# First batch's context transpose and key projection moved into the self-attention stage, with query-split and arena buffers relocated

A Trainium2 kernel in raw Bass, reviewed for correctness before it was run.

## The reference

~~~python
import numpy as np
import jax
import jax.numpy as jnp
def _softmax(x, axis=-1):
    return jax.nn.softmax(x, axis=axis)
def _gelu(x):
    return jax.nn.gelu(x, approximate=True)
def _silu(x):
    return jax.nn.silu(x)
def _sigmoid(x):
    return jax.nn.sigmoid(x)
def _layernorm(x, axis=-1, eps=1e-05):
    m = jnp.mean(x, axis=axis, keepdims=True)
    v = jnp.var(x, axis=axis, keepdims=True)
    return (x - m) / jnp.sqrt(v + eps)
def _scatter_add(tgt, idx, src, axis=0):
    return tgt.at[idx].add(src)
def _segment_sum(src, seg, n):
    return jax.ops.segment_sum(src, seg, n)
kernel_name = 'mk_decoder_postln_d1_seqx_r8_32297d'
def setup_inputs(seed: int=0):
    np.random.seed(seed)
    _w = jnp.asarray
    def _rec_inputs():
        import jax
        import jax.numpy as jnp
        _rk = jax.random.key(seed)
        x = 7.22e-05 + 1 * jax.random.normal(jax.random.fold_in(_rk, 1), (32, 56, 128), jnp.float32)
        _lenS = 56 - jax.random.randint(jax.random.fold_in(_rk, 7), (32,), 0, max(1, 56 // 4) + 1, jnp.int32)
        _lenS2 = 1500 - jax.random.randint(jax.random.fold_in(_rk, 8), (32,), 0, max(1, 1500 // 4) + 1, jnp.int32)
        _ctx_768P = jax.random.normal(jax.random.fold_in(_rk, 11), (32, 16, 96), jnp.float32)
        _ctx_768c = jax.random.dirichlet(jax.random.fold_in(_rk, 511), 0.3 * jnp.ones((16,), jnp.float32), (32, 1500))
        _ctx_768t = jnp.einsum('bsk,bkd->bsd', _ctx_768c, _ctx_768P)
        _ctx_768t = _ctx_768t * jax.lax.rsqrt(jnp.mean(jnp.square(_ctx_768t)) + 1e-12) * 0.953939
        ctx_768 = -0.000191848 + 0.999787 * (_ctx_768t + 0.3 * jax.random.normal(jax.random.fold_in(_rk, 611), (32, 1500, 96), jnp.float32))
        return (x, ctx_768)
    x, ctx_768 = _rec_inputs()
    def _L0_attn_setup():
        import jax, jax.numpy as jnp
        import numpy as np
        B, S, D = (4, 256, 128)
        key = jax.random.key(seed)
        k1, k2, k3, k4 = jax.random.split(key, 4)
        x = jax.random.normal(k1, (B, S, D), dtype=jnp.float32)
        scale = 1.0 / np.sqrt(D)
        wq = jax.random.uniform(k2, (D, D), dtype=jnp.float32, minval=-scale, maxval=scale)
        wk = jax.random.uniform(k3, (D, D), dtype=jnp.float32, minval=-scale, maxval=scale)
        wv = jax.random.uniform(k4, (D, D), dtype=jnp.float32, minval=-scale, maxval=scale)
        return {'x': x, 'wq': wq, 'wk': wk, 'wv': wv}
    _L0_attn_all = _L0_attn_setup()
    _L0_attn_in = {k: v for k, v in _L0_attn_all.items() if k in ('wq', 'wk', 'wv')}
    del _L0_attn_all
    def _L0_xattn_setup():
        import jax, jax.numpy as jnp
        import numpy as np
        NUM_HEADS = 16
        CLAMP = 10000.0
        key = jax.random.key(seed)
        ks = jax.random.split(key, 8)
        B, Nq, Nkv, Cq, Ckv = (4, 256, 256, 128, 96)
        s_q = 1.0 / np.sqrt(Cq)
        s_kv = 1.0 / np.sqrt(Ckv)
        return {'query': jax.random.normal(ks[0], (B, Nq, Cq), jnp.float32), 'key_value': jax.random.normal(ks[1], (B, Nkv, Ckv), jnp.float32), 'Wq': jax.random.normal(ks[2], (Cq, Cq), jnp.float32) * s_q, 'bq': jnp.zeros((Cq,), jnp.float32), 'Wk': jax.random.normal(ks[3], (Ckv, Cq), jnp.float32) * s_kv, 'bk': jnp.zeros((Cq,), jnp.float32), 'Wv': jax.random.normal(ks[4], (Ckv, Cq), jnp.float32) * s_kv, 'bv': jnp.zeros((Cq,), jnp.float32), 'Wo': jax.random.normal(ks[5], (Cq, Cq), jnp.float32) * s_q, 'bo': jnp.zeros((Cq,), jnp.float32)}
    _L0_xattn_all = _L0_xattn_setup()
    _L0_xattn_in = {k: v for k, v in _L0_xattn_all.items() if k in ('Wq', 'bq', 'Wk', 'bk', 'Wv', 'bv', 'Wo', 'bo')}
    del _L0_xattn_all
    def _L0_ffn_setup():
        import jax, jax.numpy as jnp
        import numpy as np
        import math
        EMBED_DIM = 128
        FFN_DIM = 512
        N_EXPERTS = 8
        TOP_K = 2
        CAP_FACTOR = 1.25
        key = jax.random.key(seed)
        k0, k1, k2, k3 = jax.random.split(key, 4)
        B, S = (4, 256)
        x = jax.random.normal(k0, (B, S, EMBED_DIM), dtype=jnp.float32)
        Wr = jax.random.normal(k1, (EMBED_DIM, N_EXPERTS), dtype=jnp.float32) * 0.02
        W1 = jax.random.normal(k2, (N_EXPERTS, EMBED_DIM, FFN_DIM), dtype=jnp.float32) * 0.02
        W2 = jax.random.normal(k3, (N_EXPERTS, FFN_DIM, EMBED_DIM), dtype=jnp.float32) * 0.02
        return {'x': x, 'Wr': Wr, 'W1': W1, 'W2': W2}
    _L0_ffn_all = _L0_ffn_setup()
    _L0_ffn_in = {k: v for k, v in _L0_ffn_all.items() if k in ('Wr', 'W1', 'W2')}
    del _L0_ffn_all
    return {'x': x, 'ctx_768': ctx_768, 'L0_attn_wq': _L0_attn_in['wq'], 'L0_attn_wk': _L0_attn_in['wk'], 'L0_attn_wv': _L0_attn_in['wv'], 'L0_xattn_Wq': _L0_xattn_in['Wq'], 'L0_xattn_bq': _L0_xattn_in['bq'], 'L0_xattn_Wk': _L0_xattn_in['Wk'], 'L0_xattn_bk': _L0_xattn_in['bk'], 'L0_xattn_Wv': _L0_xattn_in['Wv'], 'L0_xattn_bv': _L0_xattn_in['bv'], 'L0_xattn_Wo': _L0_xattn_in['Wo'], 'L0_xattn_bo': _L0_xattn_in['bo'], 'L0_ffn_Wr': _L0_ffn_in['Wr'], 'L0_ffn_W1': _L0_ffn_in['W1'], 'L0_ffn_W2': _L0_ffn_in['W2']}
def reference(x, ctx_768, L0_attn_wq, L0_attn_wk, L0_attn_wv, L0_xattn_Wq, L0_xattn_bq, L0_xattn_Wk, L0_xattn_bk, L0_xattn_Wv, L0_xattn_bv, L0_xattn_Wo, L0_xattn_bo, L0_ffn_Wr, L0_ffn_W1, L0_ffn_W2):
    import jax
    import jax.numpy as jnp
    def _L0_attn_ref(x, wq, wk, wv):
        import jax, jax.numpy as jnp
        import numpy as np
        B, S, D = (4, 256, 128)
        d = wq.shape[0]
        q = x @ wq.T
        k = x @ wk.T
        v = x @ wv.T
        scores = jnp.einsum('bqd,bkd->bqk', q, k) / np.sqrt(float(d))
        a = jax.nn.softmax(scores, axis=-2)
        a = jnp.triu(a)
        attn = jnp.swapaxes(a, -2, -1) @ v
        return attn
    def _L0_xattn_ref(query, key_value, Wq, bq, Wk, bk, Wv, bv, Wo, bo):
        import jax, jax.numpy as jnp
        import numpy as np
        NUM_HEADS = 16
        CLAMP = 10000.0
        B, Nq, Cq = query.shape
        Nkv = key_value.shape[1]
        H = NUM_HEADS
        D = Cq // H
        scale = D ** (-0.5)
        q = (query @ Wq + bq).reshape(B, Nq, H, D).transpose(0, 2, 1, 3)
        k = (key_value @ Wk + bk).reshape(B, Nkv, H, D).transpose(0, 2, 1, 3)
        v = (key_value @ Wv + bv).reshape(B, Nkv, H, D).transpose(0, 2, 1, 3)
        attn = jnp.einsum('bhqd,bhkd->bhqk', q, k) * scale
        attn = jnp.clip(attn, -CLAMP, CLAMP)
        attn = jax.nn.softmax(attn, axis=-1)
        attn = jnp.where(jnp.any(jnp.isnan(attn)), jnp.asarray(1.0 / Nkv, attn.dtype), attn)
        x = jnp.einsum('bhqk,bhkd->bqhd', attn, v).reshape(B, Nq, Cq)
        return x @ Wo + bo
    def _L0_ffn_ref(x, Wr, W1, W2):
        import jax, jax.numpy as jnp
        import numpy as np
        import math
        EMBED_DIM = 128
        FFN_DIM = 512
        N_EXPERTS = 8
        TOP_K = 2
        CAP_FACTOR = 1.25
        B, S, D = x.shape
        t = B * S
        xf = x.reshape(t, D)
        probs = jax.nn.softmax(xf.astype(jnp.float32) @ Wr, axis=-1)
        topk_probs, topk_experts = jax.lax.top_k(probs, TOP_K)
        cap = max(math.ceil(t * TOP_K * CAP_FACTOR / N_EXPERTS), 1)
        y = jnp.zeros_like(xf)
        for e in range(N_EXPERTS):
            mask = topk_experts == e
            gate = jnp.sum(jnp.where(mask, topk_probs, 0.0), axis=-1)
            has = jnp.any(mask, axis=-1)
            g_masked = jnp.where(has, gate, -jnp.inf)
            vals, idx = jax.lax.top_k(g_masked, cap)
            g = jnp.where(jnp.isfinite(vals), vals, 0.0)
            xe = xf[idx]
            h = jax.nn.relu(xe @ W1[e]) @ W2[e]
            y = y.at[idx].add(g[:, None] * h)
        return y.reshape(B, S, D)
    x = _layernorm(x + _L0_attn_ref(x, L0_attn_wq, L0_attn_wk, L0_attn_wv), axis=-1)
    x = _layernorm(x + _L0_xattn_ref(x, ctx_768, L0_xattn_Wq, L0_xattn_bq, L0_xattn_Wk, L0_xattn_bk, L0_xattn_Wv, L0_xattn_bv, L0_xattn_Wo, L0_xattn_bo), axis=-1)
    x = _layernorm(x + _L0_ffn_ref(x, L0_ffn_Wr, L0_ffn_W1, L0_ffn_W2), axis=-1)
    return x
_drawn_inputs = setup_inputs
def setup_inputs(seed=0):
    import zlib
    import numpy as np
    out = dict(_drawn_inputs(seed))
    spreads = {'L0_xattn_bq': (0.0, 0.355),
     'L0_xattn_bk': (0.0, 0.8),
     'L0_xattn_bv': (0.0, 0.1),
     'L0_xattn_bo': (0.0, 0.1)}
    factors = {'L0_attn_wq': 2.86,
     'L0_attn_wk': 2.812,
     'L0_ffn_Wr': 3.915,
     'L0_ffn_W1': 4.146,
     'L0_ffn_W2': 3.473}
    for name, (base, spread) in spreads.items():
        noise = np.random.default_rng([zlib.crc32(name.encode()), seed]).standard_normal(out[name].shape)
        drawn = base * np.exp(spread * noise) if base else spread * noise
        out[name] = jnp.asarray(drawn.astype(out[name].dtype))
    for name, factor in factors.items():
        out[name] = (out[name] * factor).astype(out[name].dtype)
    return out
~~~

## The kernel before

This version passed the check below.

Parts that the change does not touch are left out, as marked.

~~~python
import math
from collections import namedtuple
from itertools import islice
from contextlib import ExitStack
import concourse.bass as bass
from concourse import mybir
F32 = mybir.dt.float32
F32R = mybir.dt.float32r
I32 = mybir.dt.int32
ALU = mybir.AluOpType
ACT = mybir.ActivationFunctionType
AX = mybir.AxisListType
B, S, D = 32, 56, 128
NK, DC = 1500, 96
H, DH = 16, 8
NE, FF, TOPK = 8, 512, 2
CAP = max(math.ceil(B * S * TOPK * 1.25 / NE), 1)
EPS, CLAMP = 1e-5, 10000.0
TT = 2 * S
NT = B // 2
QT = 4
NQ = NT // QT
QC = QT * TT
CK = 125
NC = NK // CK
KB = 500
NB = NK // KB
G2 = H // 2
UNITS = NE * NQ
ROUNDS = 7 + 23 + 2
EARLY, BETWEEN = 10, 42
V_SLOTS = (9, 10, 11)
SLOTS = 4
FC = FF // 128
NEG = -3.0e38
HQ = H * S
RG = HQ // 128
HG = H // 4
AP_ = RG * NB
SUM = 0
V3, V1 = 3 * DH + 1, DH + 1
VC = 4 * (V3 + V1)
PLAIN = 9000.0
ARENA = 19700
PRIME = 4
Quad = namedtuple("Quad", "xq xT u v s e aT nm rs ri y stats mv ve rstd pad")
def decoder_kernel(nc, gate_rows, x, ctx_in, wq, wk, wv, xWq, xbq, xWk, xbk, xWv, xbv, xWo, xbo, Wr, W1, W2, out):
    stack = ExitStack()
    def sb(name, shape, dt=F32):
        return stack.enter_context(nc.sbuf_tensor(name, shape, dt))
    def sem(name):
        return stack.enter_context(nc.semaphore(name))
    with stack:
        psum = stack.enter_context(nc.psum_tensor("psum", [128, 8, 512], F32))
# ... lines 55 to 104 left out
        start = used[0]
        def quad_buffers(first, second):
            a, b = lambda *shape: at(*shape, place=first), lambda *shape: at(*shape, place=second)
            used[0] = len_of[id(first)]
            big = dict(xq=a(TT, QT, D), xT=a(128, QC), u=a(128, QC), v=a(TT, QT, D), s=a(TT, QT, TT), e=a(TT, QT, TT))
            len_of[id(first)], used[0] = used[0], len_of[id(second)] if second is not first else used[0]
            small = dict(aT=b(TT, QT, TT), nm=b(TT, QT), rs=b(TT, QT), ri=b(TT, QT), y=b(TT, QT, D),
                         stats=b(TT, QT, 6), mv=b(TT, QT, 2), ve=b(TT, QT), rstd=b(TT, QT), pad=b(1, 1))
            len_of[id(second)] = used[0]
            return Quad(**big, **small)
        outputs_place = OS_all[:].rearrange("p s n -> p (s n)")
        queries_place = arena[:, 0:start]
        rest_place = arena[:, start:ARENA]
        len_of = {id(outputs_place): 0, id(queries_place): 0, id(rest_place): 0}
        quads1 = [quad_buffers(p, r) for p, r in ((rest_place, rest_place), (outputs_place, outputs_place),
                                                  (queries_place, queries_place), (outputs_place, queries_place))]
        after1 = start + len_of[id(rest_place)]
        used[0] = start
        quads3 = [Quad(*[None] * 10, y=at(TT, QT, D), stats=at(TT, QT, 6), mv=at(TT, QT, 2),
                       ve=at(TT, QT), rstd=at(TT, QT), pad=at(1, 1)) for _ in range(NQ)]
        gates = [at(128, NQ, QC) for _ in range(2)]
        used[0] = 0
        results = at(128, UNITS // 2, QC, place=outputs_place)
        y_sum = Qt_all[:].rearrange("p (q n) -> p q n", q=NQ)
        x_hi = K_hi[:].rearrange("p a k -> p (a k)")[:, 0:B * S]
        x_lo = Q_bd[:].rearrange("p a h q -> p (a h q)")
        used[0] = 0
        expert_place = K_st[:].rearrange("p a g k -> p (a g k)")
        h_hi, h_lo = [[at(128, FC, QC, place=expert_place) for _ in range(2)] for _ in range(2)]
        w1_hi, w1_lo = [[at(128, FF, place=expert_place) for _ in range(2)] for _ in range(2)]
        w2_hi, w2_lo = [[at(128, FC, 128, place=expert_place) for _ in range(2)] for _ in range(2)]
        Q_hi = K_hi[:].rearrange("p a k -> p (a k)")[:, 0:B * S]
        Q_lo = Q_bd[:].rearrange("p a h q -> p (a h q)")
        used[0] = start
        P2 = [at(CK, HQ) for _ in range(2)]
        K_lo = at(128, NK)
        O_sb = at(128, SLOTS * S)
        R_sb = at(128, SLOTS * S)
        mx = at(128, RG, NB)
        used[0] = max(used[0], after1)
        C2 = at(CK, NC, DC)
        ctxT2 = at(DC + 1, 2, NK)
        V2 = [at(CK, NC, VC) for _ in range(2)]
        m2x = at(128, RG)
        m_high = at(128, RG)
        m_low = at(128, RG)
        chk = at(128, 1)
        chk_sum = at(128, 1)
        bad = at(128, 2)
        used[0] = start
        C = at(CK, NC, DC)
        ctxT = at(DC + 1, NK)
        KT = at(128, NK)
        V = at(CK, NC, 128)
        Qbd = at(128, H, S)
        Sc = at(TT, NK)
        P = at(TT, NK)
        PT = at(CK, NC, TT)
        Om = at(TT, 128)
        OT = at(128, 2, S)
# ... lines 165 to 185 left out
        G = at(128, TT)
# ... lines 187 to 216 left out
        W_ = [sem(f"w_{p}") for p in range(2)]
        G_ = [sem(f"g_{p}") for p in range(2)]
        g_out, out_done = sem("g_out"), sem("out_done")
        F = {n: sem("f_" + n) for n in ("cTp", "cT", "kp", "k", "khi", "klo", "vp", "v", "qa", "qs", "ap", "am", "mx", "ab", "m", "mTp", "mr",
                                        "bp", "e", "pv", "o", "rp", "r", "os", "chk", "ready", "clear", "bad", "sum", "flag")}
        X_ = [sem(f"x_{n}") for n in range(NQ)]
        D_ = {n: sem("d_" + n) for n in ("c", "khi0", "khi1", "klo0", "klo1", "mrow", "q")}
# ... lines 224 to 246 left out
        def _(sp):
            for t, src in ((w_sb["wq"], wq), (w_sb["wk"], wk), (w_sb["wv"], wv), (w_sb["xWq"], xWq), (w_sb["xWo"], xWo)):
                sp.dma_start(t[:], src).then_inc(weights, 16)
            sp.dma_start(bq_col[:], xbq.rearrange("(p a) -> p a", a=1)).then_inc(weights, 16)
            sp.dma_start(WkA[0:DC, :], xWk).then_inc(weights, 16)
            sp.dma_start(WkA[DC:DC + 1, :], xbk.rearrange("(a p) -> a p", a=1)).then_inc(weights, 16)
            sp.dma_start(WvA[0:DC, :], xWv).then_inc(weights, 16)
            sp.dma_start(WvA[DC:DC + 1, :], xbv.rearrange("(a p) -> a p", a=1)).then_inc(weights, 16)
            sp.dma_start(bo_row[:], xbo.rearrange("(a p) -> a p", a=1)).then_inc(weights, 16)
            sp.dma_start(Wr_sb[:], Wr).then_inc(weights, 16)
# ... lines 257 to 259 left out
            for n in range(NQ):
                sp.dma_start(quads1[n].xq, xv[n]).then_inc(X_[n], 16)
            cv = ctx_in.rearrange("b (p c) d -> b p c d", c=NC)
            def load_context(b):
                sp.dma_start(C2, cv[bass.ds(b, 1), :, :, :].rearrange("a p c d -> (a p) c d")).then_inc(D_["c"], 16)
            load_context(0)
            sp.wait_ge(S1["split"], NQ + PRIME)
            for q, part in enumerate((Q_hi, Q_lo, Q_hi)):
                for g in range(HG):
                    sp.dma_start(Qs_all[32 * q:32 * q + 32, g, :], part[32 * g:32 * g + 32, :].bitcast(F32)).then_inc(D_["q"], 16)
            def period(b, par, half):
                if has(b, 1):
                    sp.wait_ge(F["klo"], (b + 2) * NB + PRIME)
                    if not isinstance(b, int) or b >= 1:
                        sp.wait_ge(F["bp"], b * NC + PRIME)
                    for q, part in ((2, K_lo), (0, K_hi[:, 1 - par]), (1, K_hi[:, 1 - par])):
                        for g in range(HG):
                            sp.dma_start(K_st[32 * q:32 * q + 32, 1 - par, g, :].bitcast(F32), part[32 * g:32 * g + 32, :].bitcast(F32))\
                              .then_inc(D_[f"{'klo' if q == 2 else 'khi'}{1 - par}"], 16)
                if has(b, 3):
                    sp.wait_ge(F["cTp"], (b + 3) * NB + PRIME)
                    load_context(b + 3)
                if has(b, 1):
                    sp.wait_ge(F["mr"], b + 2 + PRIME)
                    last_row = Q_st[DC:DC + 1, 1 - par].rearrange("a g h q -> a (g h q)")
                    for j in range(RG):
                        sp.dma_start(last_row[:, 128 * j:128 * j + 128].bitcast(F32), max_row[j:j + 1, :].bitcast(F32)).then_inc(D_["mrow"], 16)
            periods(sp, period)
            sp.wait_ge(F["flag"], 1 + PRIME)
            clamped = sp.value_load(flag_int[0:1, 0:1], min_val=0, max_val=1)
            with sp.If(clamped > 0), sp.Fori(0, B) as i:
                sp.wait_ge(S2["cTp"], i + PRIME)
                sp.dma_start(C[:], cv[bass.ds(i, 1), :, :, :].rearrange("a p c d -> (a p) c d")).then_inc(S2["c"], 16)
            def load_weights(e, p):
# ... lines 294 to 308 left out
                    load_weights(NE - 3 + e, (NE - 3 + e) % 2)
            ov = out.rearrange("(n t b) s d -> n (b s) t d", t=QT, b=2)
            for n in range(NQ):
                sp.wait_ge(S4["xn"], n + 1 + PRIME)
                sp.dma_start(ov[n], x2_all[:, QT * n:QT * n + QT, :]).then_inc(out_done, 16)
            sp.wait_ge(out_done, 16 * NQ)
        @block.gpsimd
        def _(pool):
            g = nc.gpsimd
            n = [0]
            def step(ins):
                n[0] += 1
                ins.then_inc(pool_step, 1)
                pool.wait_ge(pool_step, n[0])
            def keep(t, pattern, base, mult, op=ALU.is_ge, fill=0.0):
                step(g.affine_select(out=t, in_=t, pattern=pattern, compare_op=op, fill=fill, base=base,
                                     channel_multiplier=mult))
            for t, v in ((ident, 0.0), (perm, 0.0)):
                step(g.memset(t[:], v))
            keep(ident[:], [[-1, 128]], 0, 1, ALU.not_equal, 1.0)
            for s in range(SLOTS - 1):
                step(g.tensor_copy(perm[:, s, :].rearrange("p (g c) -> p g c", c=32)[:, :, 1 + DH * s:1 + DH * s + DH],
                                   ident[:, 0:96].rearrange("p (g c) -> p g c", c=24)[:, :, DH * s:DH * s + DH]))
            g.tensor_copy(perm[:, 3, :].rearrange("p (g c) -> p g c", c=32)[:, :, 1:V1],
                          ident[:, 96:128].rearrange("p (g c) -> p g c", c=DH)).then_inc(consts, 1)
            for t, v in ((other_batch, 0.0), (causal, 1.0), (head_rows, 1.0), (pair_rows, 1.0), (fold_q, 0.0),
                         (expert_rows, 1.0), (before_rows, 1.0), (ones, 1.0), (minus_half, -0.5), (zrow, 0.0),
# ... lines 336 to 358 left out
            for g4 in range(4):
                keep(sum_row[:], [[0, 1]], -SUM - 32 * g4, 1, ALU.not_equal, 1.0)
            for a3 in range(3):
                step(g.tensor_copy(four_heads[32 * a3:32 * a3 + 32, :], head_rows[32 * a3:32 * a3 + 32, 4 * a3:4 * a3 + 4]))
            pool.sem_inc(consts, 1)
            for par in range(2):
                step(g.memset(V2[par][:, :, 0:4 * V3].rearrange("p c (m r) -> p c m r", r=V3)[:, :, :, SUM], 1.0))
                step(g.memset(V2[par][:, :, 4 * V3:VC].rearrange("p c (m r) -> p c m r", r=V1)[:, :, :, SUM], 1.0))
            step(g.memset(ctxT2[DC:DC + 1], 1.0))
            step(g.memset(K_st[DC:DC + 1].rearrange("p a g k -> p (a g k)").bitcast(F32), 1.0))
            pool.sem_inc(F["ready"], 1)
            for n, q in enumerate(quads1):
                pool.wait_ge(S1["ve"], n + 1 + PRIME)
                g.tensor_tensor(q.rstd, q.ve, minus_half[0:TT], ALU.pow).then_inc(S1["rstd"], 1)
            pool.wait_ge(S1["q"], NQ + PRIME)
            pool.wait_ge(D_["q"], 16 * 3 * HG)
            def period(b, par, half):
                if has(b, 2):
                    if not isinstance(b, int) or b >= 0:
                        pool.wait_ge(F["ap"], (b + 1) * AP_ + PRIME)
                    g.tensor_tensor(Q_bd[:, par], Qt_all[:, bass.ds((b + 2) * S, S)].unsqueeze(1).to_broadcast([128, H, S]),
                                    head_rows[:].unsqueeze(2).to_broadcast([128, H, S]), ALU.mult).then_inc(F["qa"], 1)
                if has(b, 1):
                    if not isinstance(b, int) or b >= 1:
                        pool.wait_ge(F["bp"], b * NC + PRIME)
                    g.tensor_tensor(Q_st[0:DC, 1 - par], Qs_all[:, :, bass.ds((b + 1) * S, S)].unsqueeze(2).to_broadcast([DC, HG, 4, S]),
                                    four_heads[:].unsqueeze(1).unsqueeze(3).to_broadcast([DC, HG, 4, S]), ALU.mult).then_inc(F["qs"], 1)
                if has(b, 2):
                    for n in range(NB):
                        pool.wait_ge(F["khi"], b * NB + (2 * NB + n + 1) + PRIME)
                        low = K_lo[:, n * KB:n * KB + KB]
                        g.tensor_tensor(low.bitcast(F32R), low, K_hi[:, par, n * KB:n * KB + KB].bitcast(F32), ALU.subtract).then_inc(F["klo"], 1)
            periods(pool, period)
            pool.wait_ge(F["flag"], 1 + PRIME)
            for n, q in enumerate(quads3):
                pool.wait_ge(S3["ve"], n + 1 + PRIME)
                g.tensor_tensor(q.rstd, q.ve, minus_half[0:TT], ALU.pow).then_inc(S3["rstd"], 1)
            for n in range(NQ):
                pool.wait_ge(S3["xnT"], n + 1 + PRIME)
                g.tensor_tensor(x_lo[:, tokens(n)], x2T[:, tokens(n)], x_hi[:, tokens(n)].bitcast(F32), ALU.subtract).then_inc(S4["x_lo"], 1)
            g.memset(y_sum, 0.0)
            def split_weights(e, p, loads):
                pool.wait_ge(W_[p], loads * 32)
                if not isinstance(e, int) or e >= 2:
                    pool.wait_ge(S4["dn"], e * NQ - NQ + PRIME)
                g.tensor_tensor(w1_hi[p], w1[:, p], ones[:, 0:1].to_broadcast([128, FF]), ALU.mult)
                g.tensor_tensor(w2_hi[p], w2[:, p], ones[:, 0:1].unsqueeze(2).to_broadcast([128, FC, 128]), ALU.mult).then_inc(S4["w_hi"], 1)
                pool.wait_ge(S4["w_hi"], e + 1 + PRIME)
                g.tensor_tensor(w1_lo[p], w1[:, p], w1_hi[p].bitcast(F32), ALU.subtract)
                g.tensor_tensor(w2_lo[p], w2[:, p], w2_hi[p].bitcast(F32), ALU.subtract).then_inc(S4["w_split"], 1)
            for e in range(NE // 2):
                split_weights(e, e % 2, e // 2 + 1)
            with pool.Fori(0, NE // 4) as i:
                for k in range(4 * NQ):
                    if k % (2 * NQ) == 0:
                        split_weights(i * 2 + (NE // 2 + k // (2 * NQ)), k // (2 * NQ), i + (NE // 4 + 1))
                    p = (k // NQ) % 2
                    pool.wait_ge(G_[p], (i * 2 + (k // (2 * NQ) + 1)) * 16)
                    pool.wait_ge(S4["y"], i * (4 * NQ) + (k + 1) + PRIME)
                    g.tensor_tensor(results[:, k], results[:, k], gates[p][:, k % NQ], ALU.mult).then_inc(S4["gated"], 1)
            for n in range(NQ):
                q = quads3[n]
                pool.wait_ge(S4["ve"], n + 1 + PRIME)
                g.tensor_tensor(q.rstd, q.ve, minus_half[0:TT], ALU.pow).then_inc(S4["rstd"], 1)
        @block.scalar
        def _(act):
            a = nc.scalar
            for n in range(NQ):
                act.wait_ge(S1["xTp"], n + 1 + PRIME)
                a.copy(quads1[n].xT, bank[n % 2][:, 0:QC]).then_inc(S1["xT"], 1)
            for n in range(NQ):
                act.wait_ge(S1["up"], n + 1 + PRIME)
                a.copy(quads1[n].u, bank[2 + n % 2][:, 0:QC]).then_inc(S1["u"], 1)
            for n in range(NQ):
                act.wait_ge(S1["vp"], n + 1 + PRIME)
                a.copy(quads1[n].v, bank[4 + n % 2][0:TT, :].rearrange("p (t d) -> p t d", t=QT)).then_inc(S1["v"], 1)
            for n in range(NQ):
                act.wait_ge(S1["max"], n + 1 + PRIME)
                a.activation(quads1[n].e, quads1[n].s, ACT.Exp).then_inc(S1["e"], 1)
            for n in range(NQ):
                act.wait_ge(S1["aTp"], n + 1 + PRIME)
                a.copy(quads1[n].aT, bank[n % 2][0:TT, 0:QC].rearrange("p (t k) -> p t k", t=QT)).then_inc(S1["aT"], 1)
            for n in range(NQ):
                act.wait_ge(S1["xnTp"], n + 1 + PRIME)
                a.copy(quads1[n].xT, bank[4 + n % 2][:, 0:QC]).then_inc(S1["xnT"], 1)
            act.wait_ge(F["ready"], 1 + PRIME)
            def period(b, par, half):
                for c in range(NC):
                    if c == 1 and has(b, -1):
                        act.wait_ge(F["pv"], b * NC + PRIME)
                        if not isinstance(b, int) or b >= 2:
                            act.wait_ge(F["os"], b - 1 + PRIME)
                        a.copy(O_sb, bank[6][:, 0:SLOTS * S]).then_inc(F["o"], 1)
                    if has(b, 0):
                        act.wait_ge(F["bp"], b * NC + (c + 1) + PRIME)
                        if not (isinstance(b, int) and b == 0 and c < 2):
                            act.wait_ge(F["pv"], b * NC + (c - 1) + PRIME)
                        a.activation(P2[c % 2].rearrange("p (n k) -> p n k", n=2), psum[0:CK, 2 + 2 * (c % 2):4 + 2 * (c % 2), 0:HQ // 2], ACT.Exp)\
                         .then_inc(F["e"], 1)
                    if c < 3 and has(b, 2):
                        act.wait_ge(F["cTp"], b * NB + (2 * NB + c + 1) + PRIME)
                        if not isinstance(b, int) or b >= 0:
                            act.wait_ge(F["vp"], (b + 1) * NB + PRIME)
                        a.copy(ctxT2[0:DC, par, c * KB:c * KB + KB], bank[7][0:DC, 0:KB]).then_inc(F["cT"], 1)
                    if 3 <= c < 6 and has(b, 2):
                        n = c - 3
                        act.wait_ge(F["kp"], b * NB + (2 * NB + n + 1) + PRIME)
                        if not isinstance(b, int) or b >= 0:
                            act.wait_ge(F["ap"], (b + 1) * AP_ + PRIME)
                            act.wait_ge(D_[f"khi{par}"], (half + 1) * (16 * 2 * HG))
                        if not isinstance(b, int) or b >= -1:
                            act.wait_ge(D_[f"klo{1 - par}"], (half + (par + 1)) * (16 * HG))
                        a.copy(K_lo[:, n * KB:n * KB + KB], bank[7][:, 0:KB]).then_inc(F["k"], 1)
                        act.wait_ge(F["k"], b * NB + (2 * NB + n + 1) + PRIME)
                        if isinstance(b, int) and b == -2 and n == 0:
                            act.wait_ge(D_["q"], 16 * 3 * HG)
                        a.copy(K_hi[:, par, n * KB:n * KB + KB], K_lo[:, n * KB:n * KB + KB]).then_inc(F["khi"], 1)
                    if c in V_SLOTS and has(b, 1):
                        n = V_SLOTS.index(c)
                        act.wait_ge(F["vp"], b * NB + (NB + n + 1) + PRIME)
                        if not isinstance(b, int) or b >= 1:
                            act.wait_ge(F["pv"], b * NC + PRIME)
                        src = bank[7][0:CK, :].rearrange("p (c k) -> p c k", c=4)
                        three = V2[1 - par][:, 4 * n:4 * n + 4, 0:4 * V3].rearrange("p c (m r) -> p c m r", r=V3)
                        one = V2[1 - par][:, 4 * n:4 * n + 4, 4 * V3:VC].rearrange("p c (m r) -> p c m r", r=V1)
                        a.copy(three[:, :, :, 1:V3], src[:, :, 0:96].rearrange("p c (m r) -> p c m r", r=24))
                        a.copy(one[:, :, :, 1:V1], src[:, :, 96:128].rearrange("p c (m r) -> p c m r", r=DH)).then_inc(F["v"], 1)
            periods(act, period)
            act.wait_ge(F["flag"], 1 + PRIME)
            clamped = act.value_load(flag_int[0:1, 0:1], min_val=0, max_val=1)
            with act.If(clamped > 0), act.Fori(0, B) as i:
                for n in range(NB):
                    act.wait_ge(S2["cTp"], i + 1 + PRIME)
                    a.copy(ctxT[0:DC, n * KB:n * KB + KB], bank[n][0:DC, 0:KB]).then_inc(S2["cT"], 1)
                for n in range(NB):
                    act.wait_ge(S2["kp"], i + 1 + PRIME)
                    a.copy(KT[:, n * KB:n * KB + KB], bank[n][:, 0:KB]).then_inc(S2["k"], 1)
                for n in range(NB):
                    act.wait_ge(S2["vp"], i + 1 + PRIME)
                    a.copy(V[:, 4 * n:4 * n + 4, :], bank[3 + n][0:CK, :].rearrange("p (c d) -> p c d", c=4)).then_inc(S2["v"], 1)
                for j in range(G2):
                    act.wait_ge(S2["m"], i * G2 + j + 1 + PRIME)
                    act.wait_ge(S2["pTp"], i * G2 + j + PRIME)
                    a.activation(P[:], Sc[:], ACT.Exp, bias=negmax[:], accum_out=rowsum[:]).then_inc(S2["e"], 1)
                    for n in range(NB):
                        act.wait_ge(S2["pTp"], i * G2 + j + 1 + PRIME)
                        a.copy(PT[:, 4 * n:4 * n + 4, :], bank[3 + n][0:CK, 0:4 * TT].rearrange("p (c q) -> p c q", c=4)).then_inc(S2["pT"], 1)
                act.wait_ge(S2["otp"], i + 1 + PRIME)
                a.copy(OT[:], bank[7][:, 0:2 * S].rearrange("p (a q) -> p a q", a=2)).then_inc(S2["ot"], 1)
            for n in range(NQ):
                act.wait_ge(S3["xnTp"], n + 1 + PRIME)
                a.copy(x2T[:, tokens(n)], bank[6 + n % 2][:, 0:QC])
                a.copy(x_hi[:, tokens(n)], bank[6 + n % 2][:, 0:QC]).then_inc(S3["xnT"], 1)
            act.wait_ge(S4["pr"], 1 + PRIME)
            a.activation(pw[:], pr[:], ACT.Exp).then_inc(S4["e"], 1)
# ... lines 514 to 534 left out
        def _(dve):
# ... lines 536 to 587 left out
            for n, q in enumerate(quads1):
                v.tensor_tensor(q.s, q.s, q.nm.unsqueeze(2).to_broadcast([TT, QT, TT]), ALU.subtract).then_inc(S1["max"], 1)
            for n, q in enumerate(quads1):
                dve.wait_ge(S1["e"], n + 1 + PRIME)
# ... lines 592 to 600 left out
            for n in range(NQ):
# ... lines 602 to 604 left out
                step(v.tensor_copy(Q_hi[:, tokens(n)], Qt_all[:, tokens(n)]))
                v.tensor_tensor(Q_lo[:, tokens(n)], Qt_all[:, tokens(n)], Q_hi[:, tokens(n)].bitcast(F32), ALU.subtract).then_inc(S1["split"], 1)
            step = tie(0)
            dve.wait_ge(S1["split"], NQ + PRIME)
# ... lines 609 to 612 left out
            dve.sem_inc(F["clear"], 1)
            def period(b, par, half):
                for c in range(NC):
                    if c == 6 and has(b, 1):
# ... lines 617 to 624 left out
                    for ahead, n in pieces(c):
# ... lines 626 to 628 left out
                        if n == 0 and (not isinstance(b, int) or b >= -1):
                            dve.wait_ge(F["mx"], b + 2 + PRIME)
                        v.reduce_max(mx[:, n // NB, n % NB:n % NB + 1], bank_of(n)[:, 0:KB], AX.X).then_inc(F["am"], 1)
                    if c == 7 and has(b, 1):
                        dve.wait_ge(F["mTp"], b + 2 + PRIME)
                        if not isinstance(b, int) or b >= 0:
                            dve.wait_ge(D_["mrow"], (b + 1) * (16 * RG))
                        v.tensor_scalar(max_row[:], bank[1][0:RG, 0:128], -1.0, None, ALU.mult).then_inc(F["mr"], 1)
                    if c in (6, 7) and has(b, -1):
# ... lines 638 to 666 left out
            with dve.If(clamped > 0):
# ... lines 668 to 704 left out
                step = tie(0, clamp_step)
                v.tensor_scalar(nan_mask[:], numbers[:], float(NK), None, ALU.is_lt).then_inc(S2["nanrow"], 1)
                dve.wait_ge(S2["nanall"], 1 + PRIME)
                step(v.tensor_scalar(nan_col[:], bank[0][:, 0:1], 0.5, None, ALU.is_ge))
# ... lines 709 to 725 left out
            step(v.reduce_max(m1[:], lg, AX.X))
            v.tensor_tensor(pr[:], lg, wide(m1), ALU.subtract).then_inc(S4["pr"], 1)
            dve.wait_ge(S4["e"], 1 + PRIME)
            early = iter(range(EARLY))
# ... lines 730 to 806 left out
        def _(pe):
# ... lines 808 to 823 left out
            for n, q in enumerate(quads1):
                pe.wait_ge(S1["xT"], n + 1 + PRIME)
                pe.wait_ge(S1["u"], n - 1 + PRIME)
                mm(bank[2 + n % 2][:, 0:QC], qk[:], q.xT, start=True, stop=True).then_inc(S1["up"], 1)
            for n, q in enumerate(quads1):
                pe.wait_ge(S1["u"], n + 1 + PRIME)
                pe.wait_ge(S1["s"], n - 1 + PRIME)
                for t in range(QT):
                    last = mm(bank[6 + n % 2][0:TT, TT * t:TT * t + TT], q.xT[:, TT * t:TT * t + TT], q.u[:, TT * t:TT * t + TT], start=True, stop=True)
                last.then_inc(S1["sp"], 1)
            for n, q in enumerate(quads1):
                pe.wait_ge(S1["v"], n - 1 + PRIME)
                for t in range(QT):
                    last = mm(bank[4 + n % 2][0:TT, D * t:D * t + D], q.xT[:, TT * t:TT * t + TT], wvT[:], start=True, stop=True)
                last.then_inc(S1["vp"], 1)
            for n, q in enumerate(quads1):
                pe.wait_ge(S1["a"], n + 1 + PRIME)
                pe.wait_ge(S1["aT"], n - 1 + PRIME)
                for t in range(QT):
                    last = t_.transpose(bank[n % 2][0:TT, TT * t:TT * t + TT], q.s[:, t, :], ident[0:TT, 0:TT])
                last.then_inc(S1["aTp"], 1)
            def attend(n, q):
                pe.wait_ge(S1["v"], n + 1 + PRIME)
                pe.wait_ge(S1["aT"], n + 1 + PRIME)
                pe.wait_ge(S1["y"], n - 1 + PRIME)
                for t in range(QT):
                    last = mm(bank[2 + n % 2][0:TT, D * t:D * t + D], q.aT[:, t, :], q.v[:, t, :], start=True, stop=True)
                last.then_inc(S1["op"], 1)
            def query(n, q):
                pe.wait_ge(S1["xn"], n + 1 + PRIME)
                for t in range(QT):
                    last = t_.transpose(bank[4 + n % 2][:, TT * t:TT * t + TT], x1_all[:, QT * n + t, :], ident[0:TT, 0:TT])
                last.then_inc(S1["xnTp"], 1)
                pe.wait_ge(S1["xnT"], n + 1 + PRIME)
                pe.wait_ge(S1["q"], n - 1 + PRIME)
                mm(bank[6 + n % 2][:, 0:QC], w_sb["xWq"][:], q.xT, start=True, stop=True).then_inc(S1["qp"], 1)
            for n, q in enumerate(quads1):
                attend(n, q)
                if n >= 2:
                    query(n - 2, quads1[n - 2])
            for n in range(NQ - 2, NQ):
                query(n, quads1[n])
            pe.wait_ge(consts, 2)
            pe.wait_ge(S1["q"], NQ + PRIME)
            def period(b, par, half):
                for c in range(NC):
                    if has(b, 0):
                        if c == 0:
                            pe.wait_ge(D_[f"khi{par}"], (half + 1) * (16 * 2 * HG))
                            pe.wait_ge(D_[f"klo{par}"], (half + 1) * (16 * HG))
                            pe.wait_ge(D_["mrow"], (b + 1) * (16 * RG))
                            pe.wait_ge(F["qs"], b + 1 + PRIME)
                        for g in range(HG):
                            last = mm(bank[2 + 2 * (c % 2) + g // 2][0:CK, 4 * S * (g % 2):4 * S * (g % 2) + 4 * S],
                                      K_st[0:DC + 1, par, g, c * CK:c * CK + CK], Q_st[:, par, g].rearrange("p h q -> p (h q)"), start=True, stop=True)
                        last.then_inc(F["bp"], 1)
                    if c < 3 and has(b, 2):
                        if c == 0:
                            pe.wait_ge(D_["c"], (b + 3) * 16)
                            if not isinstance(b, int) or b >= 0:
                                pe.wait_ge(F["v"], (b + 1) * NB + PRIME)
                            elif b == -1:
                                pe.wait_ge(F["k"], NB + PRIME)
                            else:
                                pe.wait_ge(F["ready"], 1 + PRIME)
                        else:
                            pe.wait_ge(F["cT"], b * NB + (2 * NB + c) + PRIME)
                        for k in range(4):
                            last = t_.transpose(bank[7][0:DC, CK * k:CK * k + CK], C2[:, 4 * c + k, :], ident[0:CK, 0:CK])
                        last.then_inc(F["cTp"], 1)
                    if 3 <= c < 6 and has(b, 2):
                        n = c - 3
                        if n == 0:
                            pe.wait_ge(F["cT"], b * NB + 3 * NB + PRIME)
                        else:
                            pe.wait_ge(F["k"], b * NB + (2 * NB + n) + PRIME)
                        mm(bank[7][:, 0:KB], WkA[:], ctxT2[:, par, n * KB:n * KB + KB], start=True, stop=True).then_inc(F["kp"], 1)
                    if c == 6 and has(b, -1):
                        pe.wait_ge(F["o"], b + PRIME)
                        if has(b, 2):
# ... lines 904 to 906 left out
                        else:
                            pe.wait_ge(F["r"], 2 * (b - 1) + PRIME)
                        mm(bank[7][:, 0:SLOTS * S], sum_rows[:], O_sb, start=True, stop=True).then_inc(F["rp"], 1)
                    if c in V_SLOTS and has(b, 1):
                        n = V_SLOTS.index(c)
# ... lines 912 to 921 left out
                    for ahead, n in pieces(c):
                        if not has(b, ahead):
                            if n == 1 and has(b, 1):
                                pe.wait_ge(F["mx"], b + 2 + PRIME)
                                mm(bank[1][0:RG, 0:128], m2x, ident[:], start=True, stop=True).then_inc(F["mTp"], 1)
                            continue
                        if n == 0:
                            pe.wait_ge(F["qa"], b + (ahead + 1) + PRIME)
                        if n < NB:
                            pe.wait_ge(F["khi"], b * NB + (ahead * NB + n + 1) + PRIME)
                        if n == 1:
                            if has(b, 1):
                                pe.wait_ge(F["mx"], b + 2 + PRIME)
                                mm(bank[1][0:RG, 0:128], m2x, ident[:], start=True, stop=True).then_inc(F["mTp"], 1)
                            pe.wait_ge(F["am"], b * AP_ + (ahead * AP_ + 1) + PRIME)
                        elif n == 2:
# ... lines 938 to 942 left out
                        mm(bank_of(n)[:, 0:KB], Q_bd[:, p].rearrange("p h q -> p (h q)")[:, 128 * (n // NB):128 * (n // NB) + 128],
                           K_hi[:, p, (n % NB) * KB:(n % NB) * KB + KB], start=True, stop=True).then_inc(F["ap"], 1)
                    ago = -1 if c == 0 else 0
                    if has(b, ago):
# ... lines 947 to 963 left out
            pe.wait_ge(F["bad"], 1 + PRIME)
            mm(bank[0][:, 0:1], ones[:], bad[:, 0:1], start=True, stop=True).then_inc(F["sum"], 1)
            pe.wait_ge(F["flag"], 1 + PRIME)
            clamped = pe.value_load(flag_int[0:1, 0:1], min_val=0, max_val=1)
            with pe.If(clamped > 0):
                with pe.Fori(0, B) as i:
# ... lines 970 to 972 left out
                    for c in range(NC):
                        last = t_.transpose(bank[c // 4][0:DC, CK * (c % 4):CK * (c % 4) + CK], C[:, c, :], ident[0:CK, 0:CK])
                    last.then_inc(S2["cTp"], 1)
                    pe.wait_ge(S2["cT"], i * NB + NB + PRIME)
                    for n in range(NB):
                        last = mm(bank[n][:, 0:KB], WkA[:], ctxT[:, KB * n:KB * n + KB], start=True, stop=True)
                    last.then_inc(S2["kp"], 1)
                    pe.wait_ge(S2["pT"], i * (G2 * NB) + PRIME)
                    for c in range(NC):
# ... lines 982 to 1016 left out
                pe.wait_ge(S2["nanrow"], 1 + PRIME)
                mm(bank[0][:, 0:1], ones[0:TT, :], nan_mask[:], start=True, stop=True).then_inc(S2["nanall"], 1)
            pe.wait_ge(S3["attended"], 1 + PRIME)
            def project(n):
# ... lines 1021 to 1042 left out
            def up(u, k, f, p):
# ... lines 1044 to 1049 left out
                mm(bank[f][:, 0:QC], w1_hi[p[0]][:, w_cols], x_lo[:, cols], start=False, stop=False)
                mm(bank[f][:, 0:QC], w1_lo[p[0]][:, w_cols], x_hi[:, cols], start=False, stop=True).then_inc(S4["up"], 1)
            def down(u, k, f, p):
                if f == 0:
# ... lines 1054 to 1063 left out
            for u in range(UNITS // 2):
                for f in range(FC):
                    if u * FC + f == EARLY:
                        pe.wait_ge(S4["g"], 1 + PRIME)
                        t_.transpose(bank[7][:, 0:TT], gsel[:].rearrange("p e t -> p (e t)"), ident[0:TT, 0:TT]).then_inc(S4["gTp"], 1)
                    while rounds < ROUNDS and low_parts(rounds).stop <= u * FC + f:
                        pe.wait_ge(S4["cnt"], rounds + 1 + PRIME)
                        mm(bank[6][:, 0:1], expert_rows[:], cnt[:, 0:1], start=True, stop=True).then_inc(S4["tot"], 1)
                        rounds += 1
                    up(u, u, f, ((u // NQ) % 2, u // NQ))
# ... lines 1074 to 1101 left out
_INS = ["x", "ctx_768", "L0_attn_wq", "L0_attn_wk", "L0_attn_wv", "L0_xattn_Wq", "L0_xattn_bq", "L0_xattn_Wk",
        "L0_xattn_bk", "L0_xattn_Wv", "L0_xattn_bv", "L0_xattn_Wo", "L0_xattn_bo", "L0_ffn_Wr", "L0_ffn_W1", "L0_ffn_W2"]
def kernel(**inputs):
# ... lines 1105 to 1109 left out
    for name in _INS:
        a = np.ascontiguousarray(inputs[name])
        arrays[f"in_{name}"] = a
        args.append(nc.dram_tensor(f"in_{name}", a.shape, mybir.dt.from_np(a.dtype), kind="ExternalInput").ap())
    out = nc.dram_tensor("out", (B, S, D), F32, kind="ExternalOutput").ap()
    gate_rows = nc.dram_tensor("gate_rows", (NE, B * S), F32, kind="Internal").ap()
# ... lines 1116 to 1119 left out
~~~

## The change

The pipelined cross-attention loop spent its first period transposing batch 0's context and projecting its keys while most engines had little else to do. This version does that work inside stage 1, in PSUM banks that are idle there, and its activation copies sit around the softmax exponentials. The query high/low split moves to the second half of `K_st`, `K_lo` moves past the stage 1 buffers, and quad 0's small tensors move to the query area, so that the early keys have memory of their own. `BETWEEN` is retuned so that the threshold rounds spread over more of the up-projection parts.

~~~diff
--- before.py
+++ after.py
@@ -27,9 +27,10 @@
 NB = NK // KB
 G2 = H // 2
 UNITS = NE * NQ
 ROUNDS = 7 + 23 + 2
-EARLY, BETWEEN = 10, 42
+EARLY, BETWEEN = 10, 46
+FIRST_CONTEXT, FIRST_KEYS = (2, 3, 0), (2, 3, 5)
 V_SLOTS = (9, 10, 11)
 SLOTS = 4
 FC = FF // 128
 NEG = -3.0e38
@@ -115,9 +116,9 @@
         outputs_place = OS_all[:].rearrange("p s n -> p (s n)")
         queries_place = arena[:, 0:start]
         rest_place = arena[:, start:ARENA]
         len_of = {id(outputs_place): 0, id(queries_place): 0, id(rest_place): 0}
-        quads1 = [quad_buffers(p, r) for p, r in ((rest_place, rest_place), (outputs_place, outputs_place),
+        quads1 = [quad_buffers(p, r) for p, r in ((rest_place, queries_place), (outputs_place, outputs_place),
                                                   (queries_place, queries_place), (outputs_place, queries_place))]
         after1 = start + len_of[id(rest_place)]
         used[0] = start
         quads3 = [Quad(*[None] * 10, y=at(TT, QT, D), stats=at(TT, QT, 6), mv=at(TT, QT, 2),
@@ -132,17 +133,16 @@
         expert_place = K_st[:].rearrange("p a g k -> p (a g k)")
         h_hi, h_lo = [[at(128, FC, QC, place=expert_place) for _ in range(2)] for _ in range(2)]
         w1_hi, w1_lo = [[at(128, FF, place=expert_place) for _ in range(2)] for _ in range(2)]
         w2_hi, w2_lo = [[at(128, FC, 128, place=expert_place) for _ in range(2)] for _ in range(2)]
-        Q_hi = K_hi[:].rearrange("p a k -> p (a k)")[:, 0:B * S]
-        Q_lo = Q_bd[:].rearrange("p a h q -> p (a h q)")
+        Q_hi, Q_lo = [K_st[:, 1].rearrange("p g k -> p (g k)")[:, a:a + B * S] for a in (0, B * S)]
         used[0] = start
         P2 = [at(CK, HQ) for _ in range(2)]
-        K_lo = at(128, NK)
         O_sb = at(128, SLOTS * S)
         R_sb = at(128, SLOTS * S)
         mx = at(128, RG, NB)
         used[0] = max(used[0], after1)
+        K_lo = at(128, NK)
         C2 = at(CK, NC, DC)
         ctxT2 = at(DC + 1, 2, NK)
         V2 = [at(CK, NC, VC) for _ in range(2)]
         m2x = at(128, RG)
@@ -314,13 +314,13 @@
             sp.wait_ge(out_done, 16 * NQ)
         @block.gpsimd
         def _(pool):
             g = nc.gpsimd
-            n = [0]
+            ended = [0]
             def step(ins):
-                n[0] += 1
+                ended[0] += 1
                 ins.then_inc(pool_step, 1)
-                pool.wait_ge(pool_step, n[0])
+                pool.wait_ge(pool_step, ended[0])
             def keep(t, pattern, base, mult, op=ALU.is_ge, fill=0.0):
                 step(g.affine_select(out=t, in_=t, pattern=pattern, compare_op=op, fill=fill, base=base,
                                      channel_multiplier=mult))
             for t, v in ((ident, 0.0), (perm, 0.0)):
@@ -364,15 +364,20 @@
             for par in range(2):
                 step(g.memset(V2[par][:, :, 0:4 * V3].rearrange("p c (m r) -> p c m r", r=V3)[:, :, :, SUM], 1.0))
                 step(g.memset(V2[par][:, :, 4 * V3:VC].rearrange("p c (m r) -> p c m r", r=V1)[:, :, :, SUM], 1.0))
             step(g.memset(ctxT2[DC:DC + 1], 1.0))
-            step(g.memset(K_st[DC:DC + 1].rearrange("p a g k -> p (a g k)").bitcast(F32), 1.0))
             pool.sem_inc(F["ready"], 1)
+            step(g.memset(K_st[DC:DC + 1, 0].rearrange("p g k -> p (g k)").bitcast(F32), 1.0))
+            def low_keys(b, par):
+                for n in range(NB):
+                    pool.wait_ge(F["khi"], b * NB + (2 * NB + n + 1) + PRIME)
+                    low = K_lo[:, n * KB:n * KB + KB]
+                    g.tensor_tensor(low.bitcast(F32R), low, K_hi[:, par, n * KB:n * KB + KB].bitcast(F32), ALU.subtract).then_inc(F["klo"], 1)
+            low_keys(-2, 0)
             for n, q in enumerate(quads1):
                 pool.wait_ge(S1["ve"], n + 1 + PRIME)
                 g.tensor_tensor(q.rstd, q.ve, minus_half[0:TT], ALU.pow).then_inc(S1["rstd"], 1)
             pool.wait_ge(S1["q"], NQ + PRIME)
-            pool.wait_ge(D_["q"], 16 * 3 * HG)
             def period(b, par, half):
                 if has(b, 2):
                     if not isinstance(b, int) or b >= 0:
                         pool.wait_ge(F["ap"], (b + 1) * AP_ + PRIME)
@@ -380,15 +385,16 @@
                                     head_rows[:].unsqueeze(2).to_broadcast([128, H, S]), ALU.mult).then_inc(F["qa"], 1)
                 if has(b, 1):
                     if not isinstance(b, int) or b >= 1:
                         pool.wait_ge(F["bp"], b * NC + PRIME)
+                    elif b == -1:
+                        pool.wait_ge(D_["q"], 16 * 3 * HG)
                     g.tensor_tensor(Q_st[0:DC, 1 - par], Qs_all[:, :, bass.ds((b + 1) * S, S)].unsqueeze(2).to_broadcast([DC, HG, 4, S]),
                                     four_heads[:].unsqueeze(1).unsqueeze(3).to_broadcast([DC, HG, 4, S]), ALU.mult).then_inc(F["qs"], 1)
-                if has(b, 2):
-                    for n in range(NB):
-                        pool.wait_ge(F["khi"], b * NB + (2 * NB + n + 1) + PRIME)
-                        low = K_lo[:, n * KB:n * KB + KB]
-                        g.tensor_tensor(low.bitcast(F32R), low, K_hi[:, par, n * KB:n * KB + KB].bitcast(F32), ALU.subtract).then_inc(F["klo"], 1)
+                if has(b, 2) and not (isinstance(b, int) and b == -2):
+                    low_keys(b, par)
+                if isinstance(b, int) and b == -1:
+                    step(g.memset(K_st[DC:DC + 1, 1].rearrange("p g k -> p (g k)").bitcast(F32), 1.0))
             periods(pool, period)
             pool.wait_ge(F["flag"], 1 + PRIME)
             for n, q in enumerate(quads3):
                 pool.wait_ge(S3["ve"], n + 1 + PRIME)
@@ -431,11 +437,19 @@
                 a.copy(quads1[n].u, bank[2 + n % 2][:, 0:QC]).then_inc(S1["u"], 1)
             for n in range(NQ):
                 act.wait_ge(S1["vp"], n + 1 + PRIME)
                 a.copy(quads1[n].v, bank[4 + n % 2][0:TT, :].rearrange("p (t d) -> p t d", t=QT)).then_inc(S1["v"], 1)
+            for c in range(NB):
+                act.wait_ge(F["cTp"], c + 1 + PRIME)
+                a.copy(ctxT2[0:DC, 0, c * KB:c * KB + KB], bank[FIRST_CONTEXT[c]][0:DC, 0:KB]).then_inc(F["cT"], 1)
             for n in range(NQ):
                 act.wait_ge(S1["max"], n + 1 + PRIME)
                 a.activation(quads1[n].e, quads1[n].s, ACT.Exp).then_inc(S1["e"], 1)
+            for n in range(NB):
+                act.wait_ge(F["kp"], n + 1 + PRIME)
+                a.copy(K_lo[:, n * KB:n * KB + KB], bank[FIRST_KEYS[n]][:, 0:KB]).then_inc(F["k"], 1)
+                act.wait_ge(F["k"], n + 1 + PRIME)
+                a.copy(K_hi[:, 0, n * KB:n * KB + KB], K_lo[:, n * KB:n * KB + KB]).then_inc(F["khi"], 1)
             for n in range(NQ):
                 act.wait_ge(S1["aTp"], n + 1 + PRIME)
                 a.copy(quads1[n].aT, bank[n % 2][0:TT, 0:QC].rearrange("p (t k) -> p t k", t=QT)).then_inc(S1["aT"], 1)
             for n in range(NQ):
@@ -454,14 +468,14 @@
                         if not (isinstance(b, int) and b == 0 and c < 2):
                             act.wait_ge(F["pv"], b * NC + (c - 1) + PRIME)
                         a.activation(P2[c % 2].rearrange("p (n k) -> p n k", n=2), psum[0:CK, 2 + 2 * (c % 2):4 + 2 * (c % 2), 0:HQ // 2], ACT.Exp)\
                          .then_inc(F["e"], 1)
-                    if c < 3 and has(b, 2):
+                    if c < 3 and has(b, 2) and not (isinstance(b, int) and b == -2):
                         act.wait_ge(F["cTp"], b * NB + (2 * NB + c + 1) + PRIME)
                         if not isinstance(b, int) or b >= 0:
                             act.wait_ge(F["vp"], (b + 1) * NB + PRIME)
                         a.copy(ctxT2[0:DC, par, c * KB:c * KB + KB], bank[7][0:DC, 0:KB]).then_inc(F["cT"], 1)
-                    if 3 <= c < 6 and has(b, 2):
+                    if 3 <= c < 6 and has(b, 2) and not (isinstance(b, int) and b == -2):
                         n = c - 3
                         act.wait_ge(F["kp"], b * NB + (2 * NB + n + 1) + PRIME)
                         if not isinstance(b, int) or b >= 0:
                             act.wait_ge(F["ap"], (b + 1) * AP_ + PRIME)
@@ -469,10 +483,8 @@
                         if not isinstance(b, int) or b >= -1:
                             act.wait_ge(D_[f"klo{1 - par}"], (half + (par + 1)) * (16 * HG))
                         a.copy(K_lo[:, n * KB:n * KB + KB], bank[7][:, 0:KB]).then_inc(F["k"], 1)
                         act.wait_ge(F["k"], b * NB + (2 * NB + n + 1) + PRIME)
-                        if isinstance(b, int) and b == -2 and n == 0:
-                            act.wait_ge(D_["q"], 16 * 3 * HG)
                         a.copy(K_hi[:, par, n * KB:n * KB + KB], K_lo[:, n * KB:n * KB + KB]).then_inc(F["khi"], 1)
                     if c in V_SLOTS and has(b, 1):
                         n = V_SLOTS.index(c)
                         act.wait_ge(F["vp"], b * NB + (NB + n + 1) + PRIME)
@@ -835,8 +847,18 @@
                 pe.wait_ge(S1["v"], n - 1 + PRIME)
                 for t in range(QT):
                     last = mm(bank[4 + n % 2][0:TT, D * t:D * t + D], q.xT[:, TT * t:TT * t + TT], wvT[:], start=True, stop=True)
                 last.then_inc(S1["vp"], 1)
+            pe.wait_ge(D_["c"], 16)
+            for c in range(NB):
+                for k in range(4):
+                    last = t_.transpose(bank[FIRST_CONTEXT[c]][0:DC, CK * k:CK * k + CK], C2[:, 4 * c + k, :], ident[0:CK, 0:CK])
+                last.then_inc(F["cTp"], 1)
+            pe.wait_ge(F["ready"], 1 + PRIME)
+            pe.wait_ge(S1["v"], NQ + PRIME)
+            for n in range(NB):
+                pe.wait_ge(F["cT"], NB + PRIME)
+                mm(bank[FIRST_KEYS[n]][:, 0:KB], WkA[:], ctxT2[:, 0, n * KB:n * KB + KB], start=True, stop=True).then_inc(F["kp"], 1)
             for n, q in enumerate(quads1):
                 pe.wait_ge(S1["a"], n + 1 + PRIME)
                 pe.wait_ge(S1["aT"], n - 1 + PRIME)
                 for t in range(QT):
@@ -856,8 +878,9 @@
                 last.then_inc(S1["xnTp"], 1)
                 pe.wait_ge(S1["xnT"], n + 1 + PRIME)
                 pe.wait_ge(S1["q"], n - 1 + PRIME)
                 mm(bank[6 + n % 2][:, 0:QC], w_sb["xWq"][:], q.xT, start=True, stop=True).then_inc(S1["qp"], 1)
+            pe.wait_ge(F["k"], NB + PRIME)
             for n, q in enumerate(quads1):
                 attend(n, q)
                 if n >= 2:
                     query(n - 2, quads1[n - 2])
@@ -876,23 +899,21 @@
                         for g in range(HG):
                             last = mm(bank[2 + 2 * (c % 2) + g // 2][0:CK, 4 * S * (g % 2):4 * S * (g % 2) + 4 * S],
                                       K_st[0:DC + 1, par, g, c * CK:c * CK + CK], Q_st[:, par, g].rearrange("p h q -> p (h q)"), start=True, stop=True)
                         last.then_inc(F["bp"], 1)
-                    if c < 3 and has(b, 2):
+                    if c < 3 and has(b, 2) and not (isinstance(b, int) and b == -2):
                         if c == 0:
                             pe.wait_ge(D_["c"], (b + 3) * 16)
                             if not isinstance(b, int) or b >= 0:
                                 pe.wait_ge(F["v"], (b + 1) * NB + PRIME)
-                            elif b == -1:
+                            else:
                                 pe.wait_ge(F["k"], NB + PRIME)
-                            else:
-                                pe.wait_ge(F["ready"], 1 + PRIME)
                         else:
                             pe.wait_ge(F["cT"], b * NB + (2 * NB + c) + PRIME)
                         for k in range(4):
                             last = t_.transpose(bank[7][0:DC, CK * k:CK * k + CK], C2[:, 4 * c + k, :], ident[0:CK, 0:CK])
                         last.then_inc(F["cTp"], 1)
-                    if 3 <= c < 6 and has(b, 2):
+                    if 3 <= c < 6 and has(b, 2) and not (isinstance(b, int) and b == -2):
                         n = c - 3
                         if n == 0:
                             pe.wait_ge(F["cT"], b * NB + 3 * NB + PRIME)
                         else:
~~~

## The check

The check is the build for the chip, then a run in the instruction-level simulator with its race detector on. The run must end, and the outputs must be finite and agree with the reference within bounds. The ways it can end:

A. it passes
B. a data race: two accesses to the same memory (SBUF, PSUM or DRAM) that nothing orders, a PSUM bank conflict among them
C. a semaphore race: a wait that different increments can meet, or an increment or clear that is not ordered with a wait and can change what the wait sees
D. deadlock or hang: instructions wait on each other for ever, whether the build finds the cycle, the simulator stops, or the run times out
E. NaN or inf turns up in an output or on the way
F. wrong values: finite, but they differ from the reference by more than the check allows
G. a read of memory that was never written or still holds another tile's data, or an access out of bounds
H. the build refuses the kernel: no space, an operand or instruction that the hardware rules do not allow, or a check of the builder such as low-precision accumulation
I. the chip stops the program with an error

## The review, before the run

**PSUM banks in stage 1.** The context transposes write banks 2, 3, 0.
- Banks 2 and 3 were last read by the `u` copies, and bank 0 by the `xT` copies. PE has already waited for all four of each in the `up` and `sp` loops.
- The key matmuls write 2, 3, 5 after `pe.wait_ge(F["cT"], NB + PRIME)` and `pe.wait_ge(S1["v"], NQ + PRIME)`. The first frees 2, 3 and 0; the second frees 5.
- `aTp` then reuses banks 0 and 1, behind the same `cT` wait.
- `attend` (2, 3) and `query` (4 to 7) come after `pe.wait_ge(F["k"], NB + PRIME)`, so the `K_lo` copies out of 2, 3 and 5 are done.
- At b=-1 bank 7 is protected by `pe.wait_ge(S1["q"], NQ + PRIME)`.

**Deadlock.** ACT runs xT, u, v, cT, e, k/khi, aT, xnT. PE runs up, sp, vp, cTp, kp, aTp, attend. `cT` needs only `cTp`, and `kp` needs `ready`, `v` and `cT`, all ahead of the exponentials. `k` needs `kp`, which PE issues before it waits on `S1["a"]`. Pool reaches `ready` without any stage 1 result. `low_keys(-2, 0)` needs `khi`, which does not depend on `S1["rstd"]`. No cycle was found.

**Counts.** Batch 0 still gives NB=3 increments each of `cTp`, `cT`, `kp`, `k`, `khi`, `klo`. The b=-2 branches are skipped on PE, ACT and Pool alike. At b=-1, ACT waits `cTp` for 4+c, PE waits `cT` for 3+c, and Pool waits `khi` for 4 to 6, all correct. SP's `cTp` wait of 3 before loading context 1 still protects `C2`; PE waits `D_["c"]` for 16, then 32.

**`K_st[:, 1]` as Q_hi/Q_lo.** It uses 3584 of 6000 columns.
- DVE writes, SP reads after `split`, and Pool waits `D_["q"]` at b=-1 before `qs`.
- The row-96 memset of half 1 follows that wait. SP first overwrites half 1 at b=0 after `klo` reaches 6, also behind it.
- PE reads half 1 at b=1 after `qs` reaches 2, issued after the memset's `step` wait.
- Half 0's memset precedes `qs` 1, which PE awaits at b=0.

**Removed `D_["q"]` waits.** `K_hi` and `Q_bd` no longer hold the split queries, so ACT's write and Pool's first `qa` need none. `Qs_all` is read only after the remaining wait.

**`K_lo`, `K_hi`, `ctxT2`.** ACT waits `F["k"]` between its two copies, and Pool subtracts after `khi`. The b=-1 rewrite of `K_lo` waits `D_klo0`, behind SP's `klo` wait. Pool's ones row is partition 96, while ACT writes partitions 0 to 95; PE waits `ready` before reading all 97.

**Arena.** A quad's big part is 2816 words and its small part 1013.
- The queries area now needs 1013+3829+1013=5855 words. `Qs_all`, if it is what fills that area, is 4×1792=7168.
- After `start`: P2, O_sb, R_sb and mx take 2261. `after1` lifts this to 2816, and K_lo, C2, ctxT2, V2 and the small tensors end at 11757, which is 487 more than before.
- With `start` at 7168 that is 18925 of 19700. `K_lo` begins at word 2816, clear of quad 0. What fills the arena before `start = used[0]` is not shown.
- Query-area quads are dead before `Qs_all` is written, because SP waits for all four `split` increments.

**Python state.** Pool's loops rebind `n`, and `step` is now called later, inside `period`. The counter is renamed `ended`, so it survives.

**`BETWEEN` = 46.** EARLY+BETWEEN is 56 if `low_parts` spans that range, below the 64 up parts of the first half, so every round is still issued. PE issues a round's total only after the up parts it covers, which holds for either value. The definition of `low_parts` and the DVE side are not shown.

**Numerics and dtypes.** The arithmetic is the same in new places. `K_st` already serves as the float32r area for the experts.

Least trusted: the retuned `BETWEEN` against the unseen DVE round loop, then the unseen value of `start`.

Chances: A 83%, B 6%, C 1%, D 4%, E 1%, F 2%, G 1%, H 2%, I 0%.

Forecast: A

## The result

The version failed with a data race.

~~~text
RaceCondition: Serialization hazard (Pool instruction with Q7 core 6 writing SBUF partitions 96-111 then Pool instruction with Q7 core 0 writing SBUF partitions 96-111): the earlier instruction is Pool instruction #97 and engine Pool is only synchronized with Pool instructions through #92 when the current instruction issues; two Q7 cores both reading, or both writing, the same 16 SBUF partitions at the same time can corrupt data and hang the Pool engine (seen on trn2 hardware). Make the Pool engine wait for the earlier instruction's completion before it issues the current one.
Earlier instruction:
I-712 :  PL TensorTensor wait:S[f_khi]>=10 out=[dt.float32r@arena_set+10984:[[19700, 128], [1, 500]]] in=[dt.float32@arena_set+10984:[[19700, 128], [1, 500]], dt.float32@K_hi_set+2500:[[3000, 128], [1, 500]]] op=AluOpType.subtract  update:S[f_klo]++1
Current instruction:
I-713 :  PL Memset out=[dt.float32@K_st_set+1158000:[[12000, 1], [1, 6000]]] mode=Const constant=1065353216  update:S[pool_step]++1
~~~

## The repair

A later version passed the same check. Against the failing version:

~~~diff
--- before.py
+++ after.py
@@ -387,18 +387,19 @@
                     if not isinstance(b, int) or b >= 1:
                         pool.wait_ge(F["bp"], b * NC + PRIME)
                     elif b == -1:
                         pool.wait_ge(D_["q"], 16 * 3 * HG)
                     g.tensor_tensor(Q_st[0:DC, 1 - par], Qs_all[:, :, bass.ds((b + 1) * S, S)].unsqueeze(2).to_broadcast([DC, HG, 4, S]),
                                     four_heads[:].unsqueeze(1).unsqueeze(3).to_broadcast([DC, HG, 4, S]), ALU.mult).then_inc(F["qs"], 1)
                 if has(b, 2) and not (isinstance(b, int) and b == -2):
                     low_keys(b, par)
                 if isinstance(b, int) and b == -1:
+                    pool.wait_ge(F["klo"], 2 * NB + PRIME)
                     step(g.memset(K_st[DC:DC + 1, 1].rearrange("p g k -> p (g k)").bitcast(F32), 1.0))
             periods(pool, period)
             pool.wait_ge(F["flag"], 1 + PRIME)
             for n, q in enumerate(quads3):
                 pool.wait_ge(S3["ve"], n + 1 + PRIME)
                 g.tensor_tensor(q.rstd, q.ve, minus_half[0:TT], ALU.pow).then_inc(S3["rstd"], 1)
             for n in range(NQ):
                 pool.wait_ge(S3["xnT"], n + 1 + PRIME)
                 g.tensor_tensor(x_lo[:, tokens(n)], x2T[:, tokens(n)], x_hi[:, tokens(n)].bitcast(F32), ALU.subtract).then_inc(S4["x_lo"], 1)
~~~

## Why

**The fault.** In the period body, Pool now runs these lines at b = -1:

`if has(b, 2) and not (isinstance(b, int) and b == -2):`
`low_keys(b, par)`
`if isinstance(b, int) and b == -1:`
`step(g.memset(K_st[DC:DC + 1, 1].rearrange("p g k -> p (g k)").bitcast(F32), 1.0))`

Nothing makes Pool wait for the last subtract before it issues the memset. `step` is `ins.then_inc(pool_step, 1)` followed by `pool.wait_ge(pool_step, ended[0])`. It protects what comes after the memset, not what comes before it. The subtracts only do `.then_inc(F["klo"], 1)`, and Pool itself does not read that semaphore there.

**Identifying the pair.** The earlier instruction waits for `S[f_khi]>=10`. The wait in `low_keys` is b·NB + 2·NB + n + 1 + PRIME = 3b + n + 11. With n in 0 to 2, only b = -1 and n = 2 give 10, so it is the third subtract of that trip. Its input offset 2500 in `K_hi` is half 1 (1500) plus 2·500, which agrees. Its output offset 10984 is `start` + 2816 + 1000, so `start` is 7168.

The memset is at K_st offset 1158000 = 96·12000 + 6000. That is partition 96, half 1, 6000 words.

**What collides.** The two instructions write different tensors, so no byte is shared. The hazard is over Q7 cores and partition groups. The subtract covers 128 partitions from 0, so core 6 writes partitions 96-111. The memset starts at partition 96 with one partition, and the message attributes it to core 0, as if cores were counted from the instruction's first partition. Core 0 may reach the memset while core 6 is still on the subtract, and both then write partitions 96-111.

Synchronisation reached only #92, and the subtract is #97. The code issues five Pool instructions in this trip before the memset: `qa`, `qs` and three subtracts. That fits #93 to #97.

**Why the earlier version passed.** There one memset covered both halves of row 96. It stood directly after `step(g.memset(ctxT2[DC:DC + 1], 1.0))`, so Pool had already waited for its predecessor, and its own `step` held back its successor. The new half-0 memset still stands behind that `step`, with only `pool.sem_inc(F["ready"], 1)` between, and is not reported. Half 1 had to move later because `Q_hi` and `Q_lo` now use `K_st[:, 1]`. In moving, it landed behind instructions that are not waited for.

**The repair.** It is one line, `pool.wait_ge(F["klo"], 2 * NB + PRIME)`, before the memset. 2·3 + 4 = 10 is the primed value plus three increments from `low_keys(-2, 0)` and three from this trip. The value is reached only when #97 has completed on all cores. Each core takes its instructions in order, so `qa`, `qs` and the other two subtracts are finished too. The `step` after the memset already guards the next trip's `qa`.

This is a real ordering of the two accesses, so it cures the hazard and does not merely silence the check. The repair has no other line. The moved context transposes, the bank choices, `BETWEEN` and the arena layout were left as they were, and the later version passed.

**Not settled.** The path that synchronised Pool through #92 is not fully visible, since `pieces` is left out; PE's wait on `F["qa"]`, followed by `kp` and `khi`, may be part of it. The evidence does not say whether the other four instructions would also have been reported. Moving the memset ahead of `low_keys` alone would still leave it behind `qs` and `qa` unless those were waited for (not run).

## On a chip

The hazard is probably real there, though how often it would strike is not known: the tool message says that two cores writing the same 16 partitions at once can corrupt data and hang the Pool engine, and that this was seen on trn2 hardware. The Trainium skill's GPSIMD Engine Reference supports the missing order, since consecutive Pool instructions are no barrier between Q7 cores. That core 0 serves a one-partition instruction at partition 96 rests on the tool message alone, and no chip run of this kernel is shown.

## The review in hindsight

The review forecast A and gave B 6%. The gap is under `K_st[:, 1]`: "The row-96 memset of half 1 follows that wait", then "issued after the memset's `step` wait". It followed the bytes of `K_st` against DVE, SP and PE, and that ordering was right. It never asked what Pool itself had in flight when the memset was issued, and so took Pool's own queue as sufficient order.

The code gave the signs. `step` waits only after its instruction. The three subtracts in `low_keys` end in `.then_inc(F["klo"], 1)` with no Pool wait on it. The memset starts at partition `DC` = 96 while its neighbours start at 0. In the version before, the same memset stood right behind another `step`. Knowing that Pool instructions do not fence the cores was a reason to ask what was still in flight there. The collision itself follows from the core numbering in the tool message; a rule that gives core k partitions 16k to 16k+15 would put both writes on core 6.

The distrust went to `BETWEEN` and `start`. The message confirms the review's guess that `start` is 7168, and the one-line repair left `BETWEEN` alone.

## What to carry to other kernels

When a Pool instruction is moved, check the Pool instructions that may still be in flight in front of it as well as the readers of its data. A helper that waits after its own instruction gives no protection against an unwaited predecessor.

Treat a Pool instruction that starts at a partition other than 0 as possibly run by other Q7 cores than its neighbours, even when the tensors are different. Check that Pool waits for the completion of the Pool instructions before it, and for its own completion before the next one.
